# A change to a kernel

A Trainium2 kernel in raw Bass. Each change is traced through the code before it is run; then its result is given, and at the end why.

## The inputs

From the reference program:

~~~python
kernel_name = 'mk_sandwich_d1_jaxref_r8_2f03ac'
~~~

The reference program's inputs, by name, type and shape:

~~~text
L0_attn_x: float32 [8, 512, 128]
L0_attn_norm_g: float32 [128]
L0_attn_norm_b: float32 [128]
L0_attn_f_Win: float32 [512, 128]
L0_attn_f_convw: float32 [256, 1, 4]
L0_attn_f_convb: float32 [256]
L0_attn_f_Wx: float32 [40, 256]
L0_attn_f_Wdt: float32 [256, 8]
L0_attn_f_bdt: float32 [256]
L0_attn_f_Alog: float32 [256, 16]
L0_attn_f_D: float32 [256]
L0_attn_f_Wout: float32 [128, 256]
L0_attn_b_Win: float32 [512, 128]
L0_attn_b_convw: float32 [256, 1, 4]
L0_attn_b_convb: float32 [256]
L0_attn_b_Wx: float32 [40, 256]
L0_attn_b_Wdt: float32 [256, 8]
L0_attn_b_bdt: float32 [256]
L0_attn_b_Alog: float32 [256, 16]
L0_attn_b_D: float32 [256]
L0_attn_b_Wout: float32 [128, 256]
L0_ffn_ln1_w: float32 [128]
L0_ffn_ln2_w: float32 [128]
L0_ffn_wqkv: float32 [192, 128]
L0_ffn_wo: float32 [128, 128]
L0_ffn_gate_w: float32 [8, 128]
L0_ffn_w13: float32 [8, 512, 128]
L0_ffn_w2: float32 [8, 128, 256]
~~~

## The kernel

This version passes the check below. Parts that the changes do not touch are left out, as marked.

~~~python
from contextlib import ExitStack
import numpy as np
import concourse.bass as bass
from concourse import mybir
ALU = mybir.AluOpType
ACT = mybir.ActivationFunctionType
F32 = mybir.dt.float32
BF16 = mybir.dt.bfloat16
F16 = mybir.dt.float16
P = 128
NB = 8
SEQ = 512
DM = 128
# ... lines 14 to 42 left out
def mamba_phase(nc, sems, x, x1, cscr, w):
    with ExitStack() as ctx:
# ... lines 45 to 48 left out
        count = Counts()
# ... lines 50 to 142 left out
        end_rstd = sig("end_rstd", 2)
# ... lines 144 to 151 left out
        def sp_x_load(sp, b, first=False):
# ... lines 153 to 182 left out
        def _(sp):
# ... lines 184 to 191 left out
            with sp.Fori(0, NB - 1) as b:
# ... lines 193 to 197 left out
            sp_store(sp, NB - 1)
            sp.wait_ge(x1_stored, count(x1_stored, NB - 1, 16))
# ... lines 200 to 315 left out
        def _(pe):
# ... lines 317 to 331 left out
            with pe.Fori(0, NB - 1) as b:
                pe_unit(pe, b, 1, front=(b + 1, 0), tail=(b, 0), after=(b + 1, 0))
                pe_unit(pe, b + 1, 0, front=(b + 1, 1), tail=(b, 1), after=(b + 1, 1))
            pe_unit(pe, NB - 1, 1, tail=(NB - 1, 0))
            pe_ygt(pe, NB - 1, 1, last_unit=True)
            for c in range(TC):
                pe_out(pe, NB - 1, c)
        def act_xpad(act, b, r):
# ... lines 340 to 343 left out
            nc.scalar.activation(out[:, ::-1] if r else out, wp[:, 1, :], ACT.Identity,
                                 bias=ncol[:, 1:2], scale=ncol[:, 0:1]).then_inc(xpad_done, 1)
        def act_silu_u(act, b, d, k):
# ... lines 347 to 355 left out
            nc.scalar.activation(u[:, h, :], wp[:, h, :], ACT.Silu, bias=col[:, d, h, 0:1]).then_inc(silu_done, 1)
        def act_silu_z(act, b, d, k):
# ... lines 358 to 361 left out
            nc.scalar.activation(sz[:, d, 2 * h:2 * h + 2, :], wp[:, h, :].rearrange("p (c n) -> p c n", c=2),
                                 ACT.Silu).then_inc(silu_done, 1)
# ... lines 364 to 379 left out
        def act_soft(act, b, d, h, k):
# ... lines 381 to 390 left out
            elif k == 2:
                act.wait_ge(soft_done, count(soft_done, b, n + 1))
                nc.scalar.activation(t_abs[:, :], t_abs[:, :], ACT.Exp, scale=-1.0).then_inc(soft_done, 1)
# ... lines 394 to 396 left out
        def act_ud(act, b, d, h):
            if h == 0:
                act.wait_ge(y_added, count(y_added, b, y_count(d - 1, 0)))
            nc.scalar.activation(ud[:, h, :], u[:, h, :], ACT.Copy, scale=col[:, d, h, 2:3]).then_inc(ud_done, 1)
        def act_da(act, b, d, s):
# ... lines 402 to 405 left out
            nc.scalar.activation(da[:, s % NDA, :], dt[:, d, h, :], ACT.Exp,
                                 scale=a_neg[:, d, h, n:n + 1]).then_inc(da_done, 1)
# ... lines 408 to 413 left out
        def act_front(act, b, d, at, first=False):
# ... lines 415 to 441 left out
        def _(act):
# ... lines 443 to 448 left out
            nc.scalar.activation(a_neg[...], a_neg[...], ACT.Copy, scale=-1.0).then_inc(a_ready, 1)
# ... lines 450 to 455 left out
            with act.Fori(0, NB - 1) as b:
                act_unit(act, b, 1, front=(b + 1, 0), tail=(b, 0))
                act_unit(act, b + 1, 0, front=(b + 1, 1), tail=(b, 1))
            act_unit(act, NB - 1, 1, tail=(NB - 1, 0))
            act_ygt(act, NB - 1, 1, 0)
            act_ygt(act, NB - 1, 1, 1)
        def dve_ln(dve, b, k):
# ... lines 463 to 470 left out
            for c in range(TC):
# ... lines 472 to 475 left out
                else:
                    dst = (xln, xn)[k - 2]
                    i = nc.vector.tensor_scalar(dst[:, c, :], xin[:, c, :], mv[:, 0, c, 0:1],
                                                ln_r[:, k - 2, c:c + 1], ALU.subtract, ALU.mult)
# ... lines 480 to 482 left out
        def dve_dt(dve, b, d, k):
# ... lines 484 to 487 left out
            else:
                dve.wait_ge(dt_done, count(dt_done, b, 2 * d + 1))
                dve.wait_ge(dbu_done, count(dbu_done, b, STEPS * (d - 1)))
                nc.vector.tensor_tensor(dtu[:, d], dt[:, d], u[:, :, :], ALU.mult).then_inc(dt_done, 1)
        def dve_dbu(dve, b, d, s):
# ... lines 493 to 498 left out
            nc.vector.tensor_tensor(dbu[:, s % 2, :], dtu[:, d, h, :], bp[:, n % 2, :],
                                    ALU.mult).then_inc(dbu_done, 1)
        def dve_scan(dve, b, d, s):
# ... lines 502 to 504 left out
            nc.vector.tensor_tensor_scan(hb[:, s % NHB, :], da[:, s % NDA, :], dbu[:, s % 2, :], 0.0,
                                         ALU.mult, ALU.add).then_inc(scan_done, 1)
        def dve_yg(dve, b, d):
# ... lines 508 to 510 left out
            nc.vector.tensor_tensor(yg[:, :, :], yp[:, :, :], sz[:, d], ALU.mult).then_inc(yg_done, 1)
        def dve_end(dve, b, k):
# ... lines 513 to 518 left out
            else:
                if k == 1:
                    dve.wait_ge(res_done, count(res_done, b, 1))
                if k == 3:
                    dve.wait_ge(end_rstd, count(end_rstd, b, 2))
                    dve.wait_ge(x1_stored, count(x1_stored, b, 0))
                for c in range(TC):
# ... lines 526 to 529 left out
                    else:
                        i = nc.vector.tensor_scalar(x1t[:, c, :], res[:, c, :], mv[:, 1, c, 0:1],
                                                    rstd[:, 1, c:c + 1], ALU.subtract, ALU.mult)
# ... lines 533 to 554 left out
        def _(dve):
# ... lines 556 to 562 left out
            for d in range(NDIR):
                nc.vector.tensor_tensor(wu[:, d], win_u[:, d:d + 1, :].to_broadcast([P, NTAP, DI]), wu[:, d],
                                        ALU.mult).then_inc(taps_folded, 1)
# ... lines 566 to 568 left out
            with dve.Fori(0, NB - 1) as b:
                dve_unit(dve, b, 1, front=(b + 1, 0), tail=(b, 0))
                dve_unit(dve, b + 1, 0, front=(b + 1, 1), tail=(b, 1))
            dve_unit(dve, NB - 1, 1, tail=(NB - 1, 0))
            dve_yg(dve, NB - 1, 1)
            for k in range(4):
                if k == 2:
                    dve.wait_ge(end_step, count(end_step, NB - 1, 4))
                dve_end(dve, NB - 1, k)
        def pool_ln_rstd(pool, b):
            pool.wait_ge(ln_step, count(ln_step, b, 8))
            nc.gpsimd.tensor_tensor(ln_var[:, 0, :], mv[:, 0, :, 1], eps[:, :], ALU.add).then_inc(rstd_done, 1)
            nc.gpsimd.tensor_scalar(ln_var[:, 1, :], mv[:, 0, :, 1], 1.0 + EPS, EPS * EPS,
                                    ALU.mult, ALU.add).then_inc(rstd_done, 1)
            pool.wait_ge(rstd_done, count(rstd_done, b, 2))
            nc.gpsimd.tensor_tensor(ln_r[:, :, :], ln_var[:, :, :], mhalf[:, :, :], ALU.pow).then_inc(rstd_done, 1)
        def pool_end_rstd(pool, b):
            pool.wait_ge(end_step, count(end_step, b, 8))
            nc.gpsimd.tensor_tensor(rstd[:, 0, :], mv[:, 1, :, 1], eps[:, :], ALU.add).then_inc(end_rstd, 1)
            pool.wait_ge(end_rstd, count(end_rstd, b, 1))
            nc.gpsimd.tensor_tensor(rstd[:, 1, :], rstd[:, 0, :], mhalf[:, 0, :], ALU.pow).then_inc(end_rstd, 1)
# ... lines 590 to 600 left out
        def pool_hc(pool, b, d, s):
# ... lines 602 to 607 left out
            nc.gpsimd.tensor_tensor(hc[:, s % NHC, :], hb[:, s % NHB, :], cb[:, d, s // 2, :],
                                    ALU.mult).then_inc(hc_done, 1)
# ... lines 610 to 623 left out
        def _(pool):
# ... lines 625 to 634 left out
            with pool.Fori(0, NB - 1) as b:
                pool_unit(pool, b, 1, front=(b + 1, 0), tail=(b, 0))
                pool_unit(pool, b + 1, 0, front=(b + 1, 1), tail=(b, 1))
            pool_unit(pool, NB - 1, 1, tail=(NB - 1, 0))
            pool_end_rstd(pool, NB - 1)
            pool_x1(pool, NB - 1)
NHEAD, NKV, HD = 16, 4, 8
GH = NHEAD // NKV
NE, FF = 8, 256
NF = FF // P
PART_ROWS = 9 * HD
QK_ROWS = PART_ROWS + 3
SCALE = HD ** -0.5
VCOL = 32
HEAD_ROWS = 16
GROUP_PIECES = tuple(((r, 0, 0),) for r in range(GH)) + tuple(((r, 1, 0), (r, 3, 384)) for r in range(GH)) + (
    ((0, 2, 0), (1, 2, 256)), ((2, 2, 0), (3, 2, 256)))
GROUP_TILES = len(GROUP_PIECES)
ST_TILES = NKV * GROUP_TILES
PV_AT = ((5, (0, 1, 2, 3)), (9, (4, 5, 6, 7)), (11, (8, 9)))
NQ = 6
GATE_STEPS = 27
GATE_AT = (21, 21, 22, 22, 23, 23, 23, 24, 24, 25, 25, 25, 26, 26, 26, 27, 27, 27, 28, 28, 29, 29, 29, 30, 30, 31, 31)
MAX_AT = (14, 24, 33, 43)
WCOL = 2 * FF + NF * DM
I32 = mybir.dt.int32
LIFT = 3.9
MAX_TILES = [(c, h, n) for g in range(NKV) for c, n in ((0, 4), (1, 2), (2, 1), (3, 1))
             for h in range(GH * g, GH * (g + 1), n)]
MT = len(MAX_TILES)
TOP = 2
NT = TC * TOP + NE - 1
GT = 4
NG = -(-NT // GT)
NSLOT = NT * P
MOE_STEPS = 5 * NG
MAX_GROUP = MT // NKV
# ... lines 672 to 678 stand in the diff
    "v": -39, "ht": -50, "proj": (-48, -44, -42), "nm": (-6, 13), "wo": 51, "x2t": 58, "gate": 60, "count": 66,
    "den": 22, "ht_copy": -49, "part": (-41, -39, -38, -36), "v_copy": -37, "nm_copy": (-6, -5, 13, 14),
    "h2t": 59, "ex": 63,
    "og": 42, "og_fin": (44, 46, 48, 50), "post": (52, 53, 54), "in": (-80, -78), "norm": (-62, -54), "rope": (-47, -43, -41, -41),
    "nm_rem": (-5, -4, 14, 15), "ye": (145, 147), "end": (148, 150), "keep": 82,
    "gate_step": tuple(ST_TILES + t for t in GATE_AT),
    "qk_add": (-42, -39), "qk_part": (-40, -38, -37, -35), "gather": tuple(range(136, 144)), "end_rstd": 151,
    "yo": (152, 153, 154), "rms": 54, "h2n": 55, "scatter": tuple(range(71, 79)), "in_rstd": -77,
    "moe": tuple(86 + 2 * k for k in range(MOE_STEPS)),
    "down": tuple(10 * q + at for q in range(NG) for at in (93, 97)), "y_copy": tuple(10 * q + 98 for q in range(NG)),
}
def in_pairs(start):
    moe = [0] * MOE_STEPS
    down = [0] * (NF * NG)
    for q in range(NG):
        at = start + 10 * (q // 2) + q % 2
        for j in range(5):
            moe[5 * q + j] = at + 2 * j
        down[NF * q], down[NF * q + 1] = at + 6, at + 10
# ... lines 698 to 714 stand in the diff
    found = {}
    for f in range(NB):
        for name, at in dict(PLAN, **last_plan(f)).items():
            for k, s in enumerate(at if isinstance(at, tuple) else (at,)):
                found.setdefault((name, ST_TILES * f + s), []).append((f, k))
    return found
DUE = due_table()
def due(name, s):
    return DUE.get((name, s), ())
def paired(f):
    return f >= PAIRED
def piece(f, q, half):
    return 2 * NF * (q // 2) + 2 * half + q % 2 if paired(f) else NF * q + half
def slot_of_w(f, j):
    return (NT * f + j) % NWT
def slots():
    return range(-2 * ST_TILES, ST_TILES * (NB + 3))
def pv_at(b, t):
    for group in range(NKV):
        for late, js in PV_AT:
            at = GROUP_TILES * group + late
            found = b - at // ST_TILES
            if t == at % ST_TILES and valid(found):
                yield found, group, js
def ring(b, g):
    return (NKV * b + g) % NQ
def max_at(b, t):
    found = []
    for f in (b, b + 1):
        for i in range(MT):
            g, r = i // MAX_GROUP, i % MAX_GROUP
            if valid(f) and MAX_AT[g] + min(r, GROUP_TILES - 1) + ST_TILES * (f - 1) == ST_TILES * b + t:
                found.append((f, i))
    return found
def tiles(q):
    return range(GT * q, min(GT * (q + 1), NT))
def ffn_phase(nc, sems, x1, out, qscr, kscr, xs, ys, h0s, x2s, w):
    with ExitStack() as ctx:
# ... lines 753 to 756 left out
        count = Counts()
# ... lines 758 to 772 left out
        wo = sb("wo", [P, DM])
        gate = sb("gate", [P, NE])
        wt = sb("wt", [P, NWT, WCOL])
# ... lines 776 to 781 left out
        tile_no = sb("tile_no", [P, NT])
# ... lines 783 to 817 left out
        x2 = sb("x2", [P, TC, DM])
        h2n = sb("h2n", [P, TC, DM])
# ... lines 820 to 834 left out
        before = sb("before", [P, NE, NE])
# ... lines 836 to 840 left out
        ended = sb("ended", [P, NT, NE])
        exp_no = sb("exp_no", [P, NT])
        exp_i = sb("exp_i", [P, NT], I32)
        pos_e = sb("pos_e", [P, 2, TC, TOP], I32)
        wn_e = sb("wn_e", [P, 2, TC, TOP])
        x2e = sb("x2e", [P, TC, DM])
        xg = sb("xg", [P, NT, DM])
        xt = sb("xt", [P, NSLOT])
        th = sb("th", [P, 2, SEQ])
        ga = sb("ga", [P, 2, SEQ])
        g = sb("g", [P, 2, SEQ])
        ysb = sb("ysb", [P, NT, DM])
        yk = sb("yk", [P, TC, TOP, DM])
        ye = sb("ye", [P, TC, DM])
        xr = sb("xr", [P, TC, DM])
        yo = sb("yo", [P, TC, DM])
        sp_ = pb("scores", [P, 2, SEQ])
        og = pb("og", [P, SEQ])
        pa = pb("pa", [P, SEQ])
        po = pb("po", [P, SEQ])
        m0 = pb("m0", [P, SEQ])
        ms = pb("ms", [P, 2, SEQ])
# ... lines 863 to 886 left out
        st_ready = sig("st_ready", ST_TILES, "tensor")
        pv_done = sig("pv_done", ST_TILES, "tensor")
# ... lines 889 to 899 left out
        exp_done = sig("exp_done", ST_TILES, "scalar")
        den_done = sig("den_done", 2, "scalar")
        nm_act = sig("nm_act", 4, "scalar")
        th_done = sig("th_done", NG * NF, "scalar")
# ... lines 904 to 912 left out
        og_fin = sig("og_fin", 2 * TC, "vector")
# ... lines 914 to 918 left out
        ga_done = sig("ga_done", NG * NF, "vector")
        g_done = sig("g_done", NG * NF, "vector")
# ... lines 921 to 926 left out
        end_rstd = sig("end_rstd2", 2, "gpsimd")
# ... lines 928 to 932 left out
        rest_weights = ((wo, "wo"), (gate, "gate"), (tri, "tri"), (prefix32, "prefix"), (pick, "pick"), (full, "full"),
                        (tile_no, "tile_no"), (own, "own"))
        n_first, n_rest = 16 * len(first_weights), 16 * len(rest_weights)
        def rows(t, b):
# ... lines 937 to 939 left out
        def sp_xa(sp, b, first=False):
            if not first:
                sp.wait_ge(in_norm, count(in_norm, b, 0))
            sp.dma_start(flat(xa), rows(x1, b)).then_inc(xa_loaded, 16)
        def sp_xr(sp, b):
            sp.wait_ge(out_done, count(out_done, b, 0))
            sp.dma_start(flat(xr), rows(x1, b)).then_inc(xr_loaded, 16)
        def sp_h0(sp, b):
            sp.wait_ge(in_norm, count(in_norm, b, TC))
            sp.dma_start(rows(h0s, b), flat(h0)).then_inc(h0_stored, 16)
        def sp_hres(sp, b):
            sp.wait_ge(h0_stored, count(h0_stored, b, 16))
            sp.wait_ge(x2_done, count(x2_done, b, 0))
            sp.dma_start(flat(hres), rows(h0s, b)).then_inc(hres_loaded, 16)
        def sp_x2(sp, b):
            sp.wait_ge(x2_done, count(x2_done, b, 1))
            sp.dma_start(rows(x2s, b), flat(x2)).then_inc(x2_stored, 16)
        def sp_x2e(sp, b):
            sp.wait_ge(x2_stored, count(x2_stored, b, 16))
            sp.wait_ge(ye_done, count(ye_done, b, 0))
            sp.dma_start(flat(x2e), rows(x2s, b)).then_inc(x2e_loaded, 16)
# ... lines 961 to 991 left out
        def sp_xg(sp, b):
            written = count.in_register(sp, scattered, b, 16 * TC * TOP)
            taken = count.in_register(sp, xg_ready, b, 0)
            sp.wait_ge(scattered, written)
            sp.wait_ge(xg_ready, taken)
            for q in range(NG):
                j0, j1 = tiles(q)[0], tiles(q)[-1] + 1
                sp.dma_start(xg[:, j0:j1, :], xs[j0 * P:j1 * P].rearrange("(j p) m -> p j m", p=P)
                             ).then_inc(xg_loaded[q], 16)
        def sp_w(sp, b, q):
            chosen_by = count.in_register(sp, gate_step, b, 27)
            sp.wait_ge(gate_step, chosen_by)
            used, j = divmod(NT * b + tiles(q)[-1] - NWT, NT)
            if used >= 0:
                sp.wait_ge(down_done, count(down_done, used, piece(used, j // GT, NF - 1) + 1))
            for j in tiles(q):
                e = sp.value_load(exp_i[0:1, j:j + 1], min_val=0, max_val=NE - 1)
                sp.dma_start(wt[:, slot_of_w(b, j), :].unsqueeze(1), w["w_e"][bass.ds(e, 1)].rearrange("a p n -> p a n")
                             ).then_inc(w_loaded[q], 16)
        def sp_y(sp, b, q):
            made = count.in_register(sp, y_out, b, q + 1)
            taken = None if is_first(b) else count.in_register(sp, gathered, b - 1, 16 * TC * TOP)
            sp.wait_ge(y_out, made)
            if taken is not None:
                sp.wait_ge(gathered, taken)
            j0, j1 = tiles(q)[0], tiles(q)[-1] + 1
            sp.dma_start(ys[j0 * P:j1 * P].rearrange("(j p) m -> p j m", p=P), ysb[:, j0:j1]).then_inc(y_stored[q], 16)
        def sp_out(sp, b):
# ... lines 1020 to 1027 stand in the diff
                sp_x2e(sp, f)
            for f, k in due("xr", s):
                sp_xr(sp, f)
            for f, k in due("parts_out", s):
                sp_parts_out(sp, f)
                if f == 0:
                    sp.wait_ge(consts, 4)
            for f, k in due("x2", s):
                sp_x2(sp, f)
            for f, k in due("y", s):
                sp_y(sp, f, k)
            for f, k in due("parts_in", s):
                sp_parts_in(sp, f, k)
            for f, k in due("max_rows", s):
                sp_max(sp, f, k)
            for f, k in due("h0", s):
                sp_h0(sp, f)
            if s == ST_TILES + 21:
                sp.wait_ge(consts, 5)
# ... lines 1047 to 1052 stand in the diff
                sp_out(sp, f)
        @block.sync
        def _(sp):
            for s, per in credited["sync"]:
                sp.sem_inc(s, per)
            sp_xa(sp, 0, first=True)
            for dst, name in first_weights:
                sp.dma_start(dst[...], w[name]).then_inc(loaded, 16)
            for dst, name in rest_weights:
                sp.dma_start(dst[...], w[name]).then_inc(rest_loaded, 16)
            for s in slots():
                sp_slot(sp, s)
            sp.wait_ge(out_stored, count(out_stored, NB - 1, 16))
        def pe_ht(pe, b):
            pe.wait_ge(in_norm, count(in_norm, b, 2 * TC))
            pe.wait_ge(v_done, count(v_done, b, 0))
            if valid(b - 3):
                pe.wait_ge(gate_step, count(gate_step, b - 3, 20))
            for c in range(TC):
                last = nc.tensor.transpose(m0[:, c * P:(c + 1) * P], hn[:, c, :], ident[:, :])
            last.then_inc(ht_ready, 1)
        def pe_proj(pe, b, k):
            if k == 0:
                pe.wait_ge(ht_done, count(ht_done, b, 1))
# ... lines 1077 to 1091 left out
        def pe_max(pe, b, t):
# ... lines 1093 to 1098 left out
            heads = ms[:, t % 2, 0:n * width].rearrange("p (n k) -> p n k", n=n)
# ... lines 1100 to 1127 left out
        def pe_st(pe, b, t):
            if t % (ST_TILES // 2) == 0:
                half = t // (ST_TILES // 2)
                pe.wait_ge(m_loaded[half], count(m_loaded[half], b, 48))
            pe.wait_ge(exp_done, count(exp_done, b, t - 1))
            nc.tensor.matmul(blocks_of(sp_[:, t % 2, :], t), identb[:, :],
                             mask[:, 1, :].unsqueeze(1).to_broadcast([P, len(pieces(t)), P]),
                             start=True, stop=False, skip_group_check=True)
            for h, kc, at in pieces(t):
                group = ring(b, h // GH)
                last = nc.tensor.matmul(sp_[:, t % 2, at:at + SEQ - kc * P],
# ... lines 1139 to 1141 left out
        def pe_pv(pe, b, group, js):
            last_tile = GROUP_TILES * group + js[-1]
            pe.wait_ge(exp_done, count(exp_done, b, last_tile + 1))
# ... lines 1145 to 1152 left out
            for kc, h, t, at in sorted(found):
                col_tile = VCOL * (h % GH)
                last = nc.tensor.matmul(og[col_tile:col_tile + VCOL, kc * P:], vpad[:, b % 2, kc, group, :],
                                        pt[:, (ST_TILES * b + t) % NPR, at:at + SEQ - kc * P],
                                        start=opens, stop=closes, skip_group_check=True, tile_position=(0, col_tile))
            last.then_inc(pv_done, len(js))
        def pe_wo(pe, b):
            pe.wait_ge(og_fin, count(og_fin, b, 2 * TC))
# ... lines 1161 to 1166 left out
            for c in range(TC):
                last = nc.tensor.matmul(m0[:, c * P:(c + 1) * P], ot[:, c * P:(c + 1) * P], wo[:, :],
                                        start=True, stop=True)
            last.then_inc(wo_ready, 1)
        def pe_x2t(pe, b):
            pe.wait_ge(h2n_done, count(h2n_done, b, 1))
            pe.wait_ge(x2_done, count(x2_done, b, 1))
            if valid(b + 1):
                pe.wait_ge(nm_rem, count(nm_rem, b + 1, 3))
            for c in range(TC):
                last = nc.tensor.transpose(m0[:, c * P:(c + 1) * P], h2n[:, c, :], ident[:, :])
            last.then_inc(x2t_ready, 1)
        def pe_gate(pe, b):
            pe.wait_ge(h2t_done, count(h2t_done, b, 1))
            for c in range(TC):
                last = nc.tensor.matmul(m0[:, c * NE:(c + 1) * NE], h2tn[:, c * P:(c + 1) * P], gate[:, :],
                                        start=True, stop=True)
            last.then_inc(gate_ready, 1)
        def pe_count(pe, b):
            pe.wait_ge(gate_step, count(gate_step, b, 9))
            flat_ = chosen[:, :, :].rearrange("p c e -> p (c e)")
            nc.tensor.matmul(m0[:, 0:TC * NE], prefix[:, 0, :], flat_, start=True, stop=False, skip_group_check=True)
            for c in range(TC):
                later = m0[:, (c + 1) * NE:(TC + 1) * NE].rearrange("p (n e) -> p n e", e=NE)
                last = nc.tensor.matmul(later, prefix[:, 1, :], chosen[:, c, :].unsqueeze(1).to_broadcast([P, TC - c, NE]),
# ... lines 1192 to 1205 stand in the diff
            bank = bank_of(b, q)
            for i, j in enumerate(tiles(q)):
                last = nc.tensor.transpose(bank[:, i * P:(i + 1) * P], xg[:, j, :], ident[:, :])
            last.then_inc(xg_ready, 1)
        def pe_a(pe, b, q, f):
            if f == 0:
                pe.wait_ge(w_loaded[q], count(w_loaded[q], b, 16 * len(tiles(q))))
                pe.wait_ge(xt_done, count(xt_done, b, q + 1))
            else:
                pe.wait_ge(g_done, count(g_done, b, piece(b, q, 0) + 1))
            bank = bank_of(b, q)
            for i, j in enumerate(tiles(q)):
                last = nc.tensor.matmul(bank[:, i * P:(i + 1) * P], wt[:, slot_of_w(b, j), f * P:(f + 1) * P],
# ... lines 1219 to 1225 stand in the diff
                                        xt[:, j * P:(j + 1) * P], start=True, stop=True)
            last.then_inc(b_ready, 1)
        def pe_down(pe, b, q, f):
            n = piece(b, q, f)
            pe.wait_ge(g_done, count(g_done, b, n + 1))
            if f == 0:
                pe.wait_ge(y_out, count(y_out, b, max(q - 1, 0) if paired(b) else q))
            bank = out_bank_of(b, q)
            for i, j in enumerate(tiles(q)):
                last = nc.tensor.matmul(bank[:, i * P:(i + 1) * P], g[:, n % 2, i * P:(i + 1) * P],
                                        wt[:, slot_of_w(b, j), 2 * FF + f * DM:2 * FF + (f + 1) * DM],
                                        start=(f == 0 and i == 0), stop=(f == 1), skip_group_check=True)
            last.then_inc(down_done, 1)
        def pe_moe(pe, b, k):
            q, j = k // 5, k % 5
            if j == 0:
                pe_xg(pe, b, q)
            if j == 1:
                pe_a(pe, b, q, 0)
            if j == 2:
                pe_bm(pe, b, q, 0)
            if j == 3:
                pe_a(pe, b, q, 1)
            if j == 4:
                pe_bm(pe, b, q, 1)
        def pe_slot(pe, s):
            b, t = s // ST_TILES, s % ST_TILES
# ... lines 1253 to 1258 left out
            for f, k in due("wo", s):
# ... lines 1260 to 1262 left out
            for f, k in due("x2t", s):
# ... lines 1264 to 1278 left out
            for f, k in due("moe", s):
                pe_moe(pe, f, k)
            for f, k in due("down", s):
# ... lines 1282 to 1300 left out
        def act_den(act, b):
            act.wait_ge(pv_done, count(pv_done, b, ST_TILES // 2))
            act.wait_ge(og_fin, count(og_fin, b, 0))
            nc.scalar.activation(osum[:, :], og[:, :], ACT.Copy, scale=own[:, 0:1]).then_inc(den_done, 1)
            nc.scalar.activation(den[:, :], og[:, :], ACT.Copy, scale=own[:, 1:2]).then_inc(den_done, 1)
        def act_norm(act, b, which):
# ... lines 1307 to 1312 left out
            for c in range(TC):
                nc.scalar.activation(dst[:, c, :], xa[:, c, :], ACT.Identity, bias=ln_b[:, which, c:c + 1],
                                     scale=ln_r[:, which, c:c + 1]).then_inc(in_norm, 1)
        def act_ht(act, b):
            act.wait_ge(ht_ready, count(ht_ready, b, 1))
            act.wait_ge(proj_ready, count(proj_ready, b, 0))
            nc.scalar.activation(ht[:, :], m0[:, :], ACT.Copy, scale=lnw[:, 0:1]).then_inc(ht_done, 1)
        def act_v(act, b):
            act.wait_ge(proj_ready, count(proj_ready, b, 4))
            if valid(b - 2):
                act.wait_ge(pv_done, count(pv_done, b - 2, ST_TILES))
# ... lines 1324 to 1328 left out
            src, first, rem = ((qf, qp, rot), (kf, kp, rotk))[k // 2]
            if k % 2 == 0:
                act.wait_ge(rope_add, count(rope_add, b, k // 2 + 1))
                act.wait_ge(qk_written, count(qk_written, b, 0))
                act.wait_ge(part_pool, count(part_pool, b, 0))
                nc.scalar.activation(first[:, 0, :], src[:, :], ACT.Copy).then_inc(part_act, 1)
            else:
                act.wait_ge(part_pool, count(part_pool, b, k))
                nc.scalar.activation(first[:, 1, :], rem[:, 0, :], ACT.Copy).then_inc(part_act, 1)
        def act_exp(act, b, t):
            act.wait_ge(st_ready, count(st_ready, b, t + 1))
            act.wait_ge(pv_done, count(pv_done, b, t + 1 - NPR))
            width = sum(SEQ - kc * P for _, kc, _ in pieces(t))
            scores_in = sp_[:, t % 2, 0:width]
            nc.scalar.activation(pt[:, (ST_TILES * b + t) % NPR, 0:width], scores_in, ACT.Exp, bias=lift[:, :],
                                 scale=SCALE).then_inc(exp_done, 1)
        def act_nm(act, b, half, k):
            if k == 0:
                act.wait_ge(nm_ready, count(nm_ready, b, half + 1))
                act.wait_ge(m_loaded[1 - half], count(m_loaded[1 - half], b, 48 * half))
                nc.scalar.activation(nm[:, 0, :], m0[0:NHEAD // 2, :], ACT.Copy, scale=-1.0).then_inc(nm_act, 1)
            else:
                act.wait_ge(nm_rem, count(nm_rem, b, 2 * half + 1))
                nc.scalar.activation(nm[:, 1, :], nmr[:, :], ACT.Copy).then_inc(nm_act, 1)
# ... lines 1353 to 1361 stand in the diff
            nc.scalar.activation(h2tn[:, :], m0[:, :], ACT.Copy, scale=lnw[:, 1:2]).then_inc(h2t_done, 1)
        def act_ex(act, b):
            act.wait_ge(gate_step, count(gate_step, b, 3))
            nc.scalar.activation(ex[:, :, :], ex[:, :, :], ACT.Exp).then_inc(ex_done, 1)
        def act_y(act, b, q):
            act.wait_ge(down_done, count(down_done, b, piece(b, q, NF - 1) + 1))
            act.wait_ge(y_stored[q], count(y_stored[q], b, 0))
            j0, j1 = tiles(q)[0], tiles(q)[-1] + 1
            nc.scalar.activation(ysb[:, j0:j1].rearrange("p j m -> p (j m)"), out_bank_of(b, q)[:, 0:(j1 - j0) * P],
                                 ACT.Copy).then_inc(y_out, 1)
        def act_xt(act, b, q):
            act.wait_ge(xg_ready, count(xg_ready, b, q + 1))
            act.wait_ge(b_ready, count(b_ready, b, piece(b, q, NF - 1) + 1 - NG * NF))
            n = len(tiles(q)) * P
            nc.scalar.activation(xt[:, q * SEQ:q * SEQ + n], bank_of(b, q)[:, 0:n], ACT.Copy,
                                 scale=lnw[:, 1:2]).then_inc(xt_done, 1)
        def act_moe(act, b, k):
            q, j = k // 5, k % 5
            if j in (1, 3):
                act_th(act, b, q, j // 2)
        def act_slot(act, s):
            b, t = s // ST_TILES, s % ST_TILES
            for f, k in due("moe", s - 1):
                if k % 5 == 0:
# ... lines 1386 to 1390 left out
            for f, k in due("moe", s):
                act_moe(act, f, k)
            for f, k in due("y_copy", s):
# ... lines 1394 to 1404 left out
            for f, k in due("h2t", s):
# ... lines 1406 to 1432 left out
        def dve_rope(dve, b, k):
# ... lines 1434 to 1438 left out
            if k < 2:
                nc.vector.tensor_tensor(rot[:, k, :], m0[:, :], trig[:, k, :], ALU.mult).then_inc(rope_mul, 1)
            else:
                at = 32 * (k - 2)
                nc.vector.tensor_tensor(rotk[:, k - 2, :], m0[at:at + 32, :], trig[0:32, k - 2, :],
                                        ALU.mult).then_inc(rope_mul, 1)
        def dve_max(dve, b, t):
# ... lines 1446 to 1449 left out
            nc.vector.reduce_max(mx[:, c, h:h + n],
                                 ms[:, t % 2, 0:n * (c + 1) * P].rearrange("p (n k) -> p n k", n=n),
                                 mybir.AxisListType.X).then_inc(max_done, 1)
        def dve_nm(dve, b, half, k):
            if k == 0:
                dve.wait_ge(nm_act, count(nm_act, b, 2 * half + 1))
                dve.wait_ge(nm_rem, count(nm_rem, b, 2 * half))
                nc.vector.scalar_tensor_tensor(nmr[:, :], m0[0:NHEAD // 2, :], -1.0, nm[:, 0, :],
                                               ALU.mult, ALU.subtract).then_inc(nm_rem, 1)
# ... lines 1459 to 1461 left out
        def dve_og(dve, b):
            dve.wait_ge(pv_done, count(pv_done, b, ST_TILES))
            dve.wait_ge(den_done, count(den_done, b, 2))
            nc.vector.scalar_tensor_tensor(den[:, :], og[:, :], own[:, 0:1], den[:, :], ALU.mult, ALU.add
                                           ).then_inc(og_add, 1)
            nc.vector.scalar_tensor_tensor(osum[:, :], og[:, :], own[:, 1:2], osum[:, :], ALU.mult, ALU.add
# ... lines 1468 to 1471 left out
        def dve_og_fin(dve, b, c):
# ... lines 1473 to 1476 left out
            nc.vector.reciprocal(rec[:, cols], den_own[:, cols]).then_inc(og_fin, 1)
            dve.wait_ge(og_fin, count(og_fin, b, 2 * c + 1))
            nc.vector.tensor_tensor(ot[:, cols], osum[:, cols], rec[:, cols], ALU.mult).then_inc(og_fin, 1)
        def dve_post(dve, b, k):
            if k == 0:
# ... lines 1482 to 1486 left out
                nc.vector.tensor_tensor(x2[:, :, :], m0[:, :].rearrange("p (c m) -> p c m", c=TC), hres[:, :, :],
                                        ALU.add).then_inc(x2_done, 1)
            elif k == 1:
                dve.wait_ge(x2_done, count(x2_done, b, 1))
                dve_stats(1, x2, post_step)
# ... lines 1492 to 1495 left out
        def dve_gate(dve, b, k):
# ... lines 1497 to 1513 left out
            if k == 5:
                i = v.tensor_tensor(eqm[:, :, :, :], eqm[:, :, :, :],
                                    tri[:, :, :].unsqueeze(1).to_broadcast([P, TC, NE, NE]), ALU.mult)
# ... lines 1517 to 1525 left out
            if k == 10:
                dve.wait_ge(ex_done, count(ex_done, b, 1))
                i = v.tensor_tensor(ohx[:, :, :, :], oh[:, :, :, :],
                                    ex[:, :, :].unsqueeze(2).to_broadcast([P, TC, TOP, NE]), ALU.mult)
# ... lines 1530 to 1535 left out
            if k == 14:
                i = v.tensor_tensor(wn[:, :, :], wk_[:, :, :], wsum[:, 1, :].unsqueeze(2).to_broadcast([P, TC, TOP]),
                                    ALU.mult)
# ... lines 1539 to 1544 left out
            if k == 17:
                i = v.tensor_tensor(before[:, :, :], tri[:, :, :], nt[:, :].unsqueeze(1).to_broadcast([P, NE, NE]),
                                    ALU.mult)
            if k == 18:
                i = v.reduce_sum(first[:, :], before[:, :, :], mybir.AxisListType.X)
            if k == 19:
                i = v.scalar_tensor_tensor(slot_of[:, :, :], first[:, :].unsqueeze(1).to_broadcast([P, TC, NE]),
                                           float(P), m0[:, 0:TC * NE].rearrange("p (c e) -> p c e", c=TC),
                                           ALU.mult, ALU.add)
            if k == 20:
                i = v.tensor_tensor(ohx[:, :, :, :], oh[:, :, :, :],
                                    slot_of[:, :, :].unsqueeze(2).to_broadcast([P, TC, TOP, NE]), ALU.mult)
# ... lines 1557 to 1563 left out
                i = v.tensor_tensor(last_of[:, :], first[:, :], nt[:, :], ALU.add)
            if k == 24:
                i = v.tensor_tensor(ended[:, :, :], last_of[:, :].unsqueeze(1).to_broadcast([P, NT, NE]),
                                    tile_no[:, :].unsqueeze(2).to_broadcast([P, NT, NE]), ALU.is_le)
            if k == 25:
                i = v.reduce_sum(exp_no[:, :], ended[:, :, :], mybir.AxisListType.X)
            if k == 26:
                dve.wait_ge(w_loaded[NG - 1], count(w_loaded[NG - 1], b, 0))
                i = v.tensor_scalar(exp_i[:, :], exp_no[:, :], NE - 1.0, None, ALU.min)
            i.then_inc(s, 1)
        def dve_keep(dve, b):
            dve.wait_ge(gate_step, count(gate_step, b, GATE_STEPS))
            if valid(b - 2):
                dve.wait_ge(gathered, count(gathered, b - 2, 16 * TC * TOP))
                dve.wait_ge(ye_done, count(ye_done, b - 2, 2 * TC))
            nc.vector.tensor_copy(pos_e[:, b % 2], posi[:, :, :]).then_inc(keep_done, 1)
            nc.vector.tensor_copy(wn_e[:, b % 2], wn[:, :, :]).then_inc(keep_done, 1)
        def dve_ga(dve, b, q, f):
            n = piece(b, q, f)
            dve.wait_ge(th_done, count(th_done, b, n + 1))
            dve.wait_ge(g_done, count(g_done, b, n - 1))
            w_ = len(tiles(q)) * P
            nc.vector.scalar_tensor_tensor(ga[:, n % 2, 0:w_], th[:, n % 2, 0:w_], 1.0, bank_of(b, q)[:, 0:w_],
                                           ALU.add, ALU.mult).then_inc(ga_done, 1)
# ... lines 1588 to 1596 stand in the diff
            if k == 0:
                if j == 0:
                    dve.wait_ge(gathered, count(gathered, b, 16 * TC * TOP))
                    dve.wait_ge(keep_done, count(keep_done, b, 2))
                    dve.wait_ge(out_done, count(out_done, b, 0))
                    dve.wait_ge(x2e_loaded, count(x2e_loaded, b, 16))
                    dve.wait_ge(end_step, count(end_step, b, 0))
                for c in range(TC):
                    if j:
                        dve.wait_ge(ye_done, count(ye_done, b, c + 1))
                    nc.vector.scalar_tensor_tensor(ye[:, c, :], yk[:, c, j, :], wn_e[:, b % 2, c, j:j + 1],
                                                   ye[:, c, :] if j else x2e[:, c, :],
                                                   ALU.mult, ALU.add).then_inc(ye_done, 1)
            elif k == 1:
                dve.wait_ge(ye_done, count(ye_done, b, 2 * TC))
                dve_stats(2, ye, end_step)
            else:
# ... lines 1614 to 1620 stand in the diff
        def dve_slot(dve, s):
            b, t = s // ST_TILES, s % ST_TILES
            for f, k in due("rope", s):
# ... lines 1624 to 1630 stand in the diff
                dve_og(dve, f)
            for f, k in due("og_fin", s):
                dve_og_fin(dve, f, k)
            for f, k in due("post", s):
                if k == 2:
                    dve.wait_ge(post_step, count(post_step, f, 4))
                dve_post(dve, f, k)
            for f, k in due("in", s):
                if k == 1:
                    dve.wait_ge(in_step, count(in_step, f, 4))
                dve_in(dve, f, k)
            for f, k in due("nm_rem", s):
                dve_nm(dve, f, k // 2, k % 2)
            for f, k in due("ye", s):
                dve_end(dve, f, 0, k)
            for f, k in due("end", s):
                if k == 1:
                    dve.wait_ge(end_step, count(end_step, f, 4))
                dve_end(dve, f, k + 1)
            for f, k in due("keep", s):
# ... lines 1651 to 1656 stand in the diff
        @block.vector
        def _(dve):
            for s, per in credited["vector"]:
                dve.sem_inc(s, per)
            dve.wait_ge(loaded, n_first)
            for s in slots():
                if s == ST_TILES:
                    dve.wait_ge(rest_loaded, n_rest)
                dve_slot(dve, s)
        def pool_rstd(pool, b, side, done, at, steps, after):
            pool.wait_ge(steps, count(steps, b, after))
            nc.gpsimd.tensor_tensor(rt[:, side, 2, :], mv[:, side, :, 1], eps[:, :], ALU.add).then_inc(done, 1)
            pool.wait_ge(done, count(done, b, at + 1))
            nc.gpsimd.tensor_tensor(rt[:, side, 3, :], rt[:, side, 2, :], mhalf[:, 0, :], ALU.pow).then_inc(done, 1)
        def pool_in_rstd(pool, b):
            pool.wait_ge(in_step, count(in_step, b, 8))
            nc.gpsimd.tensor_tensor(ln_var[:, 0, :], mv[:, 0, :, 1], eps[:, :], ALU.add).then_inc(in_rstd, 1)
            nc.gpsimd.tensor_scalar(ln_var[:, 1, :], mv[:, 0, :, 1], 1.0 + EPS, EPS * EPS,
                                    ALU.mult, ALU.add).then_inc(in_rstd, 1)
            pool.wait_ge(in_rstd, count(in_rstd, b, 2))
            pool.wait_ge(in_norm, count(in_norm, b, 0))
            nc.gpsimd.tensor_tensor(ln_r[:, :, :], ln_var[:, :, :], mhalf[:, :, :], ALU.pow).then_inc(in_rstd, 1)
            nc.gpsimd.tensor_scalar(ln_m[:, :], mv[:, 0, :, 0], -1.0, None, ALU.mult).then_inc(in_rstd, 1)
            pool.wait_ge(in_rstd, count(in_rstd, b, 4))
            nc.gpsimd.tensor_tensor(ln_b[:, :, :], ln_m[:, :].unsqueeze(1).to_broadcast([P, 2, TC]), ln_r[:, :, :],
                                    ALU.mult).then_inc(in_rstd, 1)
        def pool_rms(pool, b, side, done, at, steps, after):
            pool.wait_ge(steps, count(steps, b, after))
            nc.gpsimd.tensor_tensor(rt[:, side, 0, :], mv[:, side, :, 0], mv[:, side, :, 0],
                                    ALU.mult).then_inc(done, 1)
# ... lines 1687 to 1710 left out
        def pool_h2n(pool, b):
# ... lines 1712 to 1716 left out
            nc.gpsimd.tensor_tensor(h2n[:, :, :], x2[:, :, :], r, ALU.mult).then_inc(h2n_done, 1)
        def pool_out(pool, b, k):
            mean = mv[:, 2, :, 0:1].to_broadcast([P, TC, DM])
            r = rt[:, 2, 3, :].unsqueeze(2).to_broadcast([P, TC, DM])
            if k == 0:
                pool.wait_ge(end_rstd, count(end_rstd, b, 2))
                pool.wait_ge(out_stored, count(out_stored, b, 0))
                nc.gpsimd.tensor_tensor(yo[:, :, :], ye[:, :, :], mean, ALU.subtract).then_inc(out_done, 1)
            elif k == 1:
                pool.wait_ge(out_done, count(out_done, b, 1))
                nc.gpsimd.tensor_tensor(yo[:, :, :], yo[:, :, :], r, ALU.mult).then_inc(out_done, 1)
            else:
                pool.wait_ge(out_done, count(out_done, b, 2))
                pool.wait_ge(xr_loaded, count(xr_loaded, b, 16))
                nc.gpsimd.tensor_tensor(yo[:, :, :], yo[:, :, :], xr[:, :, :], ALU.add).then_inc(out_done, 1)
        def pool_scatter(pool, b, k):
# ... lines 1733 to 1738 left out
            nc.gpsimd.indirect_dma_start(xs[:, :], bass.IndirectOffsetOnAxis(ap=posi[:, c, j:j + 1], axis=0),
                                         h2n[:, c, :], None).then_inc(scattered, 16)
# ... lines 1741 to 1750 left out
        def pool_slot(pool, s):
            b, t = s // ST_TILES, s % ST_TILES
# ... lines 1753 to 1756 left out
            for f, k in due("gather", s):
                pool_gather(pool, f, k)
            for f, k in due("rms", s):
                pool_rms(pool, f, 1, post_rstd, 0, post_step, 8)
            for f, k in due("h2n", s):
                pool_h2n(pool, f)
            for f, k in due("scatter", s):
                pool_scatter(pool, f, k)
            for f, k in due("end_rstd", s):
                pool_rstd(pool, f, 2, end_rstd, 0, end_step, 8)
            for f, k in due("yo", s):
# ... lines 1768 to 1771 left out
        def _(pool):
# ... lines 1773 to 1788 left out
            for s in slots():
                if s == ST_TILES:
# ... lines 1791 to 1793 left out
def program(nc, x, out, scratch, w_mamba, w_ffn):
    with ExitStack() as sems:
        mamba_phase(nc, sems, x, scratch["x1"], scratch["c"], w_mamba)
        ffn_phase(nc, sems, scratch["x1"], out, scratch["q"], scratch["k"],
                  scratch["xs"], scratch["ys"], scratch["h0"], scratch["x2"], w_ffn)
# ... lines 1799 to 1828 left out
def lay_out_ffn(v):
# ... lines 1830 to 1840 left out
    rows = HD * (GH * (2 * pair + odd) + r) + i % HD
    wqkv = get("wqkv")
    q, k, value = wqkv[:NHEAD * HD], wqkv[NHEAD * HD:(NHEAD + NKV) * HD], wqkv[(NHEAD + NKV) * HD:]
    return {
# ... lines 1845 to 1851 left out
        "wo": get("wo").T[rows],
# ... lines 1853 to 1859 left out
        "tile_no": np.tile(np.arange(NT, dtype=np.float32), (P, 1)),
# ... lines 1861 to 1863 left out
def kernel(**inputs):
# ... lines 1865 to 1877 left out
    out = nc.dram_tensor("out", (NB, SEQ, DM), F32, kind="ExternalOutput").ap()
    scratch = {
        "x1": nc.dram_tensor("x1_scratch", (NB, SEQ, DM), F32, kind="Internal").ap(),
        "c": nc.dram_tensor("c_scratch", (NDIR, NS, SEQ), F32, kind="Internal").ap(),
        "q": nc.dram_tensor("q_scratch", (3, HD, NHEAD, SEQ), BF16, kind="Internal").ap(),
        "xs": nc.dram_tensor("xs_scratch", (NSLOT, DM), F32, kind="Internal").ap(),
        "ys": nc.dram_tensor("ys_scratch", (NSLOT, DM), F32, kind="Internal").ap(),
        "h0": nc.dram_tensor("h0_scratch", (NB, SEQ, DM), F32, kind="Internal").ap(),
        "x2": nc.dram_tensor("x2_scratch", (NB, SEQ, DM), F32, kind="Internal").ap(),
        "k": nc.dram_tensor("k_scratch", (3, HD, NKV, SEQ), BF16, kind="Internal").ap(),
# ... lines 1888 to 1891 left out
~~~

## The check

Each version is built for the chip and then run in the instruction-level simulator with its race detector on. The run must end, and the outputs must be finite and agree with the reference within bounds. A version can fail by a data race, a semaphore race, a deadlock, NaN or inf, wrong values, a read of memory that it has not written, or a refusal by the build. The simulator fills memory that was never written with NaN and refuses most reads of bytes that still belong to an earlier tile.

## Change 1, to the kernel above

~~~diff
--- before.py
+++ after.py
@@ -672,7 +672,7 @@
 def valid(b):
     return 0 <= b < NB
 PAIRED = NB - 2
-NWT = 12
+NWT = NT
 PLAN = {
     "x2": 52, "parts_out": -34, "parts_in": (-34, -26, -22, -16), "hres": 40, "x2e": 120, "xr": 120, "h0": -62, "xa": -92,
     "max_rows": (-5, 14), "rows": 79, "w": (73, 83, 92, 102), "y": (99, 109, 119, 128), "out": 155,
@@ -698,17 +698,19 @@
     return {"moe": tuple(moe), "down": tuple(down), "y_copy": tuple(at + 1 for at in down[1::2])}
 def last_plan(f):
     if f == NB - 3:
-        return {"y": (99, 109, 119, 129), "gather": (132, 132, 133, 133, 134, 134, 135, 135), "ye": (137, 138),
-                "end": (139, 141), "end_rstd": 144, "yo": (144, 145, 146), "out": 147}
+        at = PLAN["down"], PLAN["y_copy"]
+        return {"down": at[0][:-1] + (125,), "y_copy": at[1][:-1] + (126,), "y": (99, 109, 119, 126),
+                "gather": (132, 132, 133, 133, 134, 134, 135, 135), "ye": (141, 142),
+                "end": (143, 144), "end_rstd": 144, "yo": (144, 145, 146), "out": 147}
     if f == NB - 2:
-        return dict(in_pairs(86), w=(73, 80, 87, 97), y=(98, 99, 108, 109), x2e=108, xr=108,
-                    gather=(111, 111, 112, 112, 113, 113, 114, 114), ye=(116, 117), end=(118, 119), end_rstd=120,
-                    yo=(120, 121, 122), out=123)
+        return dict(in_pairs(85), w=(73, 77, 77, 96), y=(97, 98, 107, 108), x2e=107, xr=107,
+                    gather=(111, 111, 112, 112, 113, 113, 114, 114), ye=(117, 118), end=(119, 120), end_rstd=121,
+                    yo=(121, 122, 123), out=124)
     if f == NB - 1:
-        return dict(in_pairs(68), og_fin=(43, 44, 45, 46), wo=47, post=(48, 49, 50), x2=48, rms=50, h2n=51, x2t=53, h2t=53,
+        return dict(in_pairs(68), og_fin=(43, 44, 45, 46), wo=47, post=(48, 49, 49), x2=48, rms=50, h2n=51, x2t=52, h2t=52,
                     gate=54, ex=55, count=57, gate_step=(55,) * 5 + (56,) * 4 + (57,) * 6 + (58,) * 5 + (59,) * 3 + (60,) * 4,
-                    scatter=(60, 60, 61, 61, 62, 62, 63, 63), rows=64, w=(64, 65, 67, 77), keep=61, y=(80, 81, 90, 91),
-                    x2e=84, xr=84, gather=(92, 92, 93, 93, 94, 94, 95, 95), ye=(97, 98), end=(99, 99), end_rstd=100,
+                    scatter=(59, 60, 60, 61, 61, 62, 62, 63), rows=64, w=(61, 62, 66, 67), keep=62, y=(80, 81, 90, 91),
+                    x2e=85, xr=85, gather=(92, 92, 93, 93, 94, 94, 95, 95), ye=(97, 98), end=(99, 99), end_rstd=100,
                     yo=(100, 101, 102), out=103)
     return {}
 def due_table():
@@ -1020,8 +1022,6 @@
             sp.wait_ge(out_done, count(out_done, b, 3))
             sp.dma_start(rows(out, b), flat(yo)).then_inc(out_stored, 16)
         def sp_slot(sp, s):
-            for f, k in due("rows", s):
-                sp_xg(sp, f)
             for f, k in due("hres", s):
                 sp_hres(sp, f)
             for f, k in due("x2e", s):
@@ -1047,6 +1047,8 @@
                 sp.dma_start(xs.rearrange("(j p) m -> p j m", p=P), xg[:, :, :]).then_inc(zeroed, 16)
             for f, k in due("w", s):
                 sp_w(sp, f, k)
+            for f, k in due("rows", s):
+                sp_xg(sp, f)
             for f, k in due("xa", s):
                 sp_xa(sp, f)
             for f, k in due("out", s):
@@ -1192,14 +1194,20 @@
                                         start=False, stop=(c == TC - 1), skip_group_check=True)
             last.then_inc(cnt_ready, 1)
         def bank_of(f, q):
-            return ms[:, 0, :] if paired(f) and q % 2 else pa[:, :]
+            if not paired(f):
+                return pa[:, :]
+            return ms[:, 0, :] if q % 2 else sp_[:, 0, :]
         def out_bank_of(f, q):
-            return ms[:, 1, :] if paired(f) and q % 2 else po[:, :]
+            if not paired(f):
+                return po[:, :]
+            return ms[:, 1, :] if q % 2 else sp_[:, 1, :]
         def pe_xg(pe, b, q):
             pe.wait_ge(xg_loaded[q], count(xg_loaded[q], b, 16))
             if not paired(b):
                 pe.wait_ge(g_done, count(g_done, b, NF * q))
             else:
+                if b == PAIRED and q == 0:
+                    pe.wait_ge(exp_done, count(exp_done, NB - 1, ST_TILES))
                 if b == PAIRED and q == 1:
                     pe.wait_ge(max_done, count(max_done, NB - 1, MT))
                 pe.wait_ge(g_done, count(g_done, b, piece(b, q - 2, NF - 1) + 1 if q > 1 else 0))
@@ -1219,7 +1227,10 @@
                                         xt[:, j * P:(j + 1) * P], start=True, stop=True)
             last.then_inc(a_ready, 1)
         def pe_bm(pe, b, q, f):
-            pe.wait_ge(ga_done, count(ga_done, b, piece(b, q, f) + 1))
+            if paired(b):
+                pe.wait_ge(th_done, count(th_done, b, piece(b, q, f) + 1))
+            else:
+                pe.wait_ge(ga_done, count(ga_done, b, piece(b, q, f) + 1))
             bank = bank_of(b, q)
             for i, j in enumerate(tiles(q)):
                 last = nc.tensor.matmul(bank[:, i * P:(i + 1) * P], wt[:, slot_of_w(b, j), FF + f * P:FF + (f + 1) * P],
@@ -1353,9 +1364,13 @@
         def act_th(act, b, q, f):
             n = piece(b, q, f)
             act.wait_ge(a_ready, count(a_ready, b, n + 1))
-            act.wait_ge(ga_done, count(ga_done, b, n - 1))
             w_ = len(tiles(q)) * P
-            nc.scalar.activation(th[:, n % 2, 0:w_], bank_of(b, q)[:, 0:w_], ACT.Tanh, scale=0.5).then_inc(th_done, 1)
+            if paired(b):
+                act.wait_ge(g_done, count(g_done, b, n - 1))
+                nc.scalar.activation(th[:, n % 2, 0:w_], bank_of(b, q)[:, 0:w_], ACT.Silu).then_inc(th_done, 1)
+            else:
+                act.wait_ge(ga_done, count(ga_done, b, n - 1))
+                nc.scalar.activation(th[:, n % 2, 0:w_], bank_of(b, q)[:, 0:w_], ACT.Tanh, scale=0.5).then_inc(th_done, 1)
         def act_h2t(act, b):
             act.wait_ge(x2t_ready, count(x2t_ready, b, 1))
             act.wait_ge(gate_ready, count(gate_ready, b, 0))
@@ -1588,9 +1603,14 @@
         def dve_g(dve, b, q, f):
             n = piece(b, q, f)
             dve.wait_ge(b_ready, count(b_ready, b, n + 1))
-            dve.wait_ge(ga_done, count(ga_done, b, n + 1))
             dve.wait_ge(down_done, count(down_done, b, n - 1))
             w_ = len(tiles(q)) * P
+            if paired(b):
+                dve.wait_ge(th_done, count(th_done, b, n + 1))
+                nc.vector.tensor_tensor(g[:, n % 2, 0:w_], th[:, n % 2, 0:w_], bank_of(b, q)[:, 0:w_],
+                                        ALU.mult).then_inc(g_done, 1)
+                return
+            dve.wait_ge(ga_done, count(ga_done, b, n + 1))
             nc.vector.scalar_tensor_tensor(g[:, n % 2, 0:w_], ga[:, n % 2, 0:w_], 0.5, bank_of(b, q)[:, 0:w_],
                                            ALU.mult, ALU.mult).then_inc(g_done, 1)
         def dve_end(dve, b, k, j=0):
@@ -1614,7 +1634,7 @@
                 dve_aggr(2, end_step)
         def dve_moe(dve, b, k):
             q, j = k // 5, k % 5
-            if j in (1, 3):
+            if j in (1, 3) and not paired(b):
                 dve_ga(dve, b, q, j // 2)
             if j in (2, 4):
                 dve_g(dve, b, q, j // 2 - 1)
@@ -1624,7 +1644,8 @@
                 if k < 2:
                     dve_rope(dve, f, k)
             for f, k in due("moe", s - 1):
-                dve_moe(dve, f, k)
+                if not paired(f):
+                    dve_moe(dve, f, k)
             for f, i in max_at(b, t):
                 dve_max(dve, f, i)
             for f, k in due("og", s):
@@ -1651,6 +1672,9 @@
                 dve_keep(dve, f)
             for f, k in due("gate_step", s):
                 dve_gate(dve, f, k)
+            for f, k in due("moe", s - 1):
+                if paired(f):
+                    dve_moe(dve, f, k)
             for f, k in due("rope", s):
                 if k >= 2:
                     dve_rope(dve, f, k)
~~~

### Trace

**Step 1. The diff in order.**
- `NWT = NT`: ring `wt` goes from 12 to 15 slots; affects `slot_of_w` and the `down_done` wait in `sp_w`.
- `last_plan`: new slots for batches 5, 6 and 7 (`down`, `y`, `w`, `ye`, `scatter`, `keep` and others).
- `sp_slot`: `sp_xg` moves after `sp_w`.
- `bank_of`/`out_bank_of`: paired even groups use `sp_[:, 0]` and `sp_[:, 1]` instead of `pa` and `po`; `pe_xg` gains an `exp_done` wait.
- `pe_bm`: paired waits on `th_done`, not `ga_done`.
- `act_th`: paired uses Silu and waits on `g_done`.
- `dve_g`: paired is `th * bank`, with no `ga`.
- `dve_moe`/`dve_slot`: `ga` is skipped when paired; paired work moves after `gate_step`.

**Step 2. Constants.** GROUP_TILES = 4+4+2 = 10, so ST_TILES = 40. NT = 4·2+7 = 15, NG = 4, last group has 3 tiles. PAIRED = 6. Absolute slot = 40f + entry.

**Step 3. Weight ring.** `(NT * f + j) % 15` is j. Does `sp_w` wait for the right reader? `divmod(15b + last - 15, 15)` gives (b-1, last), and `j // GT` is q. b=0 gives used = -1, no wait. For b=5, q=2: `down_done` of batch 4 ≥ piece(4,2,1)+1 = 6, the second down of that group. For b=7, q=0: piece(6,0,1)+1 = 3; paired downs are issued q0h0, q1h0, q0h1, q1h1, so three covers q0h1. Each group overwrites exactly its own old slots. Closed by that wait.

Growth is 3·768 elements per partition, 9216 bytes at fp32. Many `sb` lines are left out, so the total cannot be formed.

**Step 4. SP waits against PE.** Batch 6 `w` lands at 313, 317, 317, 336. Its needs are batch 5 downs at 297, 307, 317, 325. The third waits on PE's slot 317, and PE there needs nothing SP issues later: batch 5's rows and weights were issued well before. Batch 7 `w` is at 341, 342, 346, 347; needs are 335, 336, 345, 346. `sp_xg(7)` is at 344 and needs `xg_ready` of batch 6 (last at 336) and scatters at 339 to 343. No cycle appears.

**Step 5. `exp_i` reuse.** Gate step 26 of batch 7 is at 340 and waits `w_loaded[NG - 1], count(..., b, 0)`. Batch 6's last load is issued at 336 after its `value_load`s. Batch 7's loads at 341 wait for 27 gate steps. The register reads precede the overwrite.

**Step 6. New PSUM banks.** Is anyone still reading `sp_` when batch 6 arrives? Its first write is `pe_xg(6,0)` at 325. Batch 7's score tiles sit at 280 to 319 in PE order, and the added `exp_done, count(exp_done, NB - 1, ST_TILES)` waits for every exp reader. Bank 1 is first written by `pe_down(6,0,0)` later in the same PE queue, so the same wait covers it. `sp_` is `[P, 2, SEQ]`; if fp32 as `blocks_of` and the other banks suggest, each index is one bank, and matmuls reach at most 512 columns.

For q=2, `pe_xg` waits g_done ≥ piece(6,0,1)+1 = 3, the last reader of bank 0. For batch 7, q=0, `count(b, 0)` needs all eight of batch 6. For out bank 1: q=2 waits y_out ≥ 1 and q=3 ≥ 2, matching copies at 96 and 97; batch 7 q=0 waits for all of batch 6.

**Step 7. The activation chain.** Old: `(tanh(a/2)+1)·a·0.5·b`, which is silu(a)·b. New: Silu(a)·b, the same. Silu is already used in the first phase. `tensor_tensor` has one PSUM and one SBUF input, within the rule on one PSUM input.

Bank WAR: `pe_bm` overwrites a; its only paired reader is Silu, and `th_done ≥ n+1` covers it. `pe_a(f=1)` overwrites b after `g_done ≥ piece(b,q,0)+1`. `dve_g` reads `th` after `th_done ≥ n+1`.

Buffer reuse: `th[n % 2]` is written after g_done ≥ n-1, meaning g of n-2 is complete. At b=6, n=0 this is seven of batch 5's eight, so piece 6, slot 0, is done, and its `dve_g` had waited for its `ga`. At n=1 it is all eight. `g` reuse keeps its `down_done` n-1 wait.

**Step 8. `ga_done` no longer rises for 6 and 7.** Does any wait need it? `pe_bm`, `act_th` and `dve_g` take the other branch when paired; `ga_done` waits remain only for unpaired batches. Nothing printed hangs.

**Step 9. `xt` reuse.** `act_xt(6,0)` waits b_ready of batch 5 ≥ 8+3-8 = 3; its reader is piece 1, needing 2. q=1: ≥4, reader piece 3. q=2: ≥7, needing 6. q=3: 8. Sufficient everywhere.

**Step 10. PE order at 325.** `moe` precedes `down`: `pe_xg(6,0)` waits for all batch 5 g, the last at DVE slot 325 from b made at PE 324. Then `pe_down(5,3,1)` runs. ACT 326 copies, SP 326 stores. Gathers at 332 onward follow. No circle.

**Step 11. Pair schedule.** From start 85: a at +2, th +2, bm +4, g +5, a(h1) and down +6, bm +8, g +9, xg(q2) +10. g n=2 needs down 0 (+6); g n=3 needs down 1 (+7); PE +10 needs g n=2 (+9). Each need has an earlier supplier.

**Step 12. DVE reorder.** At 335 gate steps 0–4 of batch 7 come before batch 6's g; they need `pe_gate` at 334. PE 335 needs g made at DVE 334. Steps 5–8 at 336 feed `pe_count` at 337; step 10 needs ACT's `ex` from 335; step 19 at 338 needs the count. PE never waits for a g queued behind a gate step that itself waits on a later PE slot.

**Step 13. `keep` of batch 7, slot 342.** It waits `ye_done` of batch 5 ≥ 8; `ye` is at 341, 342. Would DVE wait on itself? `due("ye")` is before `due("keep")` in `dve_slot`, so the producer is ahead. At the old 341 it would have blocked.

**Step 14. Remaining slots.** `post` 49,49: aggregation follows stats behind `post_step ≥ 4`. `h2n` 51 precedes `x2t` 52, and `h2t` 52 only waits PE. The first `scatter` at 339 may wait for positions; its wait lines are left out, but Pool holds nothing needed by gate steps at 339–340. Batch 5 `end` 344 feeds Pool `end_rstd` 344; `yo` 346 precedes SP `xr` of batch 6 at 347. Batch 6 `yo` 363 precedes `xr` of 7 at 365. `y` of batch 6 at 337 needs gathers of 5, up to 335.

**Step 15. Weighing.** No fault follows from the printed lines. The riskiest new access is batch 6 using the score banks, closed by the `exp_done` wait for all 40 tiles of batch 7. Residual risk lies in SBUF space and the omitted waits. The forecast is a pass.

Verdict before the run: it passes the check (chance of passing: 85 in 100).

### Result

The version passed the check. It also gave the right result on a Trainium2 chip.

## Why change 1 passed

A near version deadlocked:

~~~text
DeadlockException: Deadlock detected!
simulate(): machine quiescent with 21 timeline(s) still parked — deadlock:
  Core 0: DVE waits for an instruction of its own.
  The program has branches, so an instruction said to be still to come may never run.
  Core 0: DVE is stuck at I-15271 (TensorCopy, kernel.py:1594): ye_done (Sem211) is 52 and must be >= 56. DVE I-15278 (TensorScalarPtr, kernel.py:1627) would add 1, but comes 4 instructions after this wait, on the same engine; 19 more instructions would add to it.
[cut]
~~~

From that version to this one:

~~~diff
--- before.py
+++ after.py
@@ -710,5 +710,5 @@
         return dict(in_pairs(68), og_fin=(43, 44, 45, 46), wo=47, post=(48, 49, 49), x2=48, rms=50, h2n=51, x2t=52, h2t=52,
                     gate=54, ex=55, count=57, gate_step=(55,) * 5 + (56,) * 4 + (57,) * 6 + (58,) * 5 + (59,) * 3 + (60,) * 4,
-                    scatter=(59, 60, 60, 61, 61, 62, 62, 63), rows=64, w=(61, 62, 66, 67), keep=61, y=(80, 81, 90, 91),
+                    scatter=(59, 60, 60, 61, 61, 62, 62, 63), rows=64, w=(61, 62, 66, 67), keep=62, y=(80, 81, 90, 91),
                     x2e=85, xr=85, gather=(92, 92, 93, 93, 94, 94, 95, 95), ye=(97, 98), end=(99, 99), end_rstd=100,
                     yo=(100, 101, 102), out=103)
~~~

The tight place is `dve_keep` for batch 7. It overwrites `wn_e[:, b % 2]`, the slot batch 5 also uses, so it waits `ye_done, count(ye_done, b - 2, 2 * TC)`: all eight additions of batch 5. Those additions run on the same engine, so the code's rule is queue order: the producer must be issued before the wait.

The change moves batch 5's `ye` from (137, 138) to (141, 142), that is DVE slots 341 and 342. `keep=62` puts batch 7's `keep` at 280 + 62 = 342, and `dve_slot` runs `due("ye", s)` before `due("keep", s)`. Both halves are then queued ahead of the wait.

The near version kept `keep=61`, slot 341. There only the first half, four additions, was ahead. The message shows exactly that: `ye_done` is 52 and must be 56, and DVE I-15278, which would add 1, stands behind the waiting TensorCopy I-15271 on the same engine. The 20 additions still to come (1 + 19) are 4 of batch 5 and 8 each of batches 6 and 7. In the kernel before the change, `keep=61` was safe because batch 5's additions were at slots 337 and 338.

The new use of the score banks is held by the `exp_done` wait on all `ST_TILES` of batch 7.

The trace in hindsight. The forecast was right. Step 13 decided it: it placed `ye` at 341 and 342, `keep` at 342, read the order inside `dve_slot`, and said that at 341 the engine would have blocked. The near version's message confirms this. Step 3 left the space total open, and the accepted build settles it. Step 6 took `sp_` to be fp32 with one bank per index, and step 14 rested on Pool and scatter waits that are left out; the pass found no race or deadlock there.

To carry over. When a hand-placed schedule moves a producer later, recompute the slot of every same-engine wait on its semaphore, here also from two batches later, and where both share a slot read the order inside the slot function.
